# A change to a kernel

A Trainium2 kernel in raw Bass. Each change is traced through the code before it is run; then its result is given, and at the end why.

## The inputs

From the reference program:

~~~python
kernel_name = 'mk_prb_d1_jaxref_r4_92fa31'
~~~

The reference program's inputs, by name, type and shape:

~~~text
L0_attn_x: float32 [2, 1024, 512]
L0_attn_Wq: float32 [512, 512]
L0_attn_Wk: float32 [512, 512]
L0_attn_Wv: float32 [512, 512]
L0_attn_Wo: float32 [512, 512]
L0_ffn_router_weight: float32 [8, 512]
L0_ffn_e_score_correction_bias: float32 [8]
L0_ffn_gate_w: float32 [8, 352, 512]
L0_ffn_up_w: float32 [8, 352, 512]
L0_ffn_down_w: float32 [8, 512, 352]
L0_ffn_shared_gate_w: float32 [704, 512]
L0_ffn_shared_up_w: float32 [704, 512]
L0_ffn_shared_down_w: float32 [512, 704]
~~~

## The kernel

This version passes the check below. Parts that the changes do not touch are left out, as marked.

~~~python
import concourse.bass as bass
from concourse import mybir
from contextlib import ExitStack
# ... lines 4 to 9 stand in the diff
B, S, D = 2, 1024, 512
T = B * S
H, DK = 16, 32
P = 128
NT = T // P
KC = D // P
TBW = 512
# ... lines 17 to 23 stand in the diff
SCALE = DK ** -0.5
MASKED = -1e30
# ... lines 26 to 34 stand in the diff
            turn, at = divmod(c - lag, unroll)
            if isinstance(i, int):
                if 0 <= unroll * (i + turn) + at < count:
                    stage(i + turn, at)
            else:
                stage(i + turn, at)
    for i in range(min(first, last)):
        for c in range(unroll):
            step(i, c)
    if last > first:
# ... lines 45 to 68 stand in the diff
    def psum(name, shape):
        return ctx.enter_context(nc.psum_tensor(name, shape, F32))
# ... lines 71 to 77 stand in the diff
        x_tile = sbuf("x_tile", [P, U, D])
        stats = sbuf("stats", [P, U, 6])
        moments = sbuf("moments", [P, U, 2])
        var_eps = sbuf("var_eps", [P, U])
# ... lines 82 to 87 stand in the diff
        wv_hi = sbuf("wv_hi", [P, KC, D], F32R)
        wv_lo = sbuf("wv_lo", [P, KC, D], F32R)
        v_stage = sbuf("v_stage", [P, U, H, 2 * DK], F32R)
        ps_t = [psum(f"ps_t{n}", [P, KC, P]) for n in range(U)]
        ps_v = [psum(f"ps_v{n}", [P, D]) for n in range(U)]
        x_loaded = [sem(f"x_loaded{n}") for n in range(U)]
# ... lines 94 to 105 left out
        xn_ready = sem("xn_ready")
# ... lines 107 to 109 left out
        v_done = sem("v_done")
# ... lines 111 to 116 stand in the diff
                sp.dma_start(wv_raw[:, :, :], wv).then_inc(wv_loaded, 16)
                def load(i, c):
                    t = U * i + c
                    wait(sp, xn_ready, t - U + 1)
                    sp.dma_start(x_tile[:, c, :], x[bass.ds(t * P, P), :]).then_inc(x_loaded[c], 16)
                def save(i, c):
                    t = U * i + c
# ... lines 124 to 136 stand in the diff
            def _(pool):
                nc.gpsimd.memset(ident[:, :], 0.0).then_inc(ident_zeroed, 1)
                pool.wait_ge(ident_zeroed, 1)
                nc.gpsimd.affine_select(out=ident[:, :], in_=ident[:, :], compare_op=ALU.not_equal,
                                        fill=1.0, base=0, pattern=[[-1, P]],
                                        channel_multiplier=1).then_inc(ident_ready, 1)
            @block.vector
            def _(dve):
                def normalize(i, c):
# ... lines 146 to 152 left out
                    nc.vector.tensor_scalar(var_eps[:, c:c + 1], moments[:, c, 1:2], EPS, None,
                                            ALU.add).then_inc(var_ready, 1)
                def scale(i, c):
                    t = U * i + c
                    wait(dve, std_ready, t + 1)
# ... lines 158 to 163 stand in the diff
                def lo(i, c):
# ... lines 165 to 168 left out
                def v_lo(i, c):
                    t = U * i + c
                    wait(dve, v_hi_ready, t + 1)
                    v = v_stage[:, c]
# ... lines 173 to 178 stand in the diff
                pipeline(dve, NT, U, [(0, normalize), (0, scale), (1, lo), (2, v_lo)])
            @block.scalar
# ... lines 181 to 203 left out
            def _(pe):
                pe.wait_ge(ident_ready, 1)
                def transpose(i, c):
                    t = U * i + c
                    wait(pe, xn_ready, t + 1)
                    wait(pe, lo_ready, t - U + 1)
                    for k in range(KC):
                        last = nc.tensor.transpose(ps_t[c][:, k, :], xn[:, c, k * P:(k + 1) * P],
                                                   ident[:, :])
                    last.then_inc(transposed, 1)
                def multiply(i, c):
# ... lines 215 to 223 left out
                    last.then_inc(v_done, 1)
                def first_multiply(i, c):
                    if isinstance(i, int) and i == 0 and c == 0:
# ... lines 227 to 233 stand in the diff
        CH = 2 * D // P
# ... lines 235 to 237 left out
        stage_hi = sbuf("stage_hi", [P, U, T], F32R)
        stage_lo = sbuf("stage_lo", [P, U, T], F32R)
# ... lines 240 to 244 left out
        score = sbuf("score", [P, NT, E])
        biased = sbuf("biased", [P, NT, E])
        G = E // 2
        group = sbuf("group", [P, NT, G])
        beats = sbuf("beats", [P, NT, E])
# ... lines 250 to 258 stand in the diff
        bias_loaded = sem("bias_loaded")
# ... lines 260 to 267 left out
        q_done = sem("q_done")
# ... lines 269 to 274 stand in the diff
                sp.dma_start(r_raw[:, :, :], router).then_inc(r_loaded, 16)
                sp.dma_start(bias_b[:, 0, :], bias.rearrange("(a e) -> a e", a=1).broadcast_to([P, E])).then_inc(bias_loaded, 16)
                def load(i, c):
                    t = U * i + c
                    wait(sp, w_lo_ready, t - U + 1)
                    sp.dma_start(w_raw[:, c], wqk[bass.ds(t, 1)].rearrange("a p k m -> (a p) k m")
                                 ).then_inc(w_loaded[c], 16)
# ... lines 282 to 289 stand in the diff
            @block.scalar
            def _(act):
                act.wait_ge(r_loaded, 16)
                nc.scalar.activation(r_hi[:, :, :], r_raw[:, :, :], ACT.Copy).then_inc(r_hi_ready, 1)
# ... lines 294 to 313 left out
            def _(pe):
# ... lines 315 to 330 left out
                def multiply(i, c):
                    t = U * i + c
                    wait(pe, w_lo_ready, t + 1)
                    for n in range(NTB):
                        wait(pe, q_lo_ready, NTB * (t - 1) + n + 1)
                        j = 0
                        for k in range(KC):
                            for a, b in ((w_hi, xt_hi), (w_lo, xt_hi), (w_hi, xt_lo)):
                                last = nc.tensor.matmul(ps_q[n][:, :], a[:, c, k, :],
                                                        b[:, k, n * TBW:(n + 1) * TBW],
                                                        start=(j == 0), stop=(j == 3 * KC - 1))
# ... lines 342 to 347 stand in the diff
                nc.vector.tensor_tensor(r_lo[:, :, :], r_raw[:, :, :], r_hi[:, :, :].bitcast(F32),
# ... lines 349 to 364 left out
                def then(instruction):
                    steps[0] += 1
                    instruction.then_inc(routing, 1)
# ... lines 368 to 373 stand in the diff
# ... lines 374 to 394 left out
                for j in range(2):
# ... lines 396 to 412 stand in the diff
    STEPS = B * H * NB
    QT = S // P
    ROWS = 3 * DK
    VW = 2 * DK + 2
# ... lines 417 to 425 left out
        first = max(0, (kt - 4 * qb) * P)
# ... lines 427 to 429 left out
    with ExitStack() as ctx:
        sbuf, psum, sem = allocator(nc, ctx)
# ... lines 432 to 451 left out
        head_loaded = [sem(f"head_loaded{n}") for n in range(HS)]
        row_saved = [sem(f"row_saved{n}") for n in range(HS)]
# ... lines 454 to 459 stand in the diff
# ... lines 460 to 475 left out
        with nc.Block() as block:
            @block.sync
            def _(sp):
                def load_head(i, c):
# ... lines 480 to 488 left out
# ... lines 489 to 494 stand in the diff
                    sp.dma_start(row_dram[bass.ds(g, 1), :].rearrange("a (t q) -> (a t) q", t=QT),
                                 row_stage[:, c, :].bitcast(F32)).then_inc(row_saved[c], 16)
# ... lines 497 to 503 stand in the diff
                nc.gpsimd.memset(eye[:, :], 0.0).then_inc(consts_zeroed, 1)
                pool.wait_ge(consts_zeroed, 2)
# ... lines 506 to 612 left out
            def _(pe):
# ... lines 614 to 670 left out
                def turn_o(i, c):
# ... lines 672 to 681 left out
                    last.then_inc(o_turned, 1)
# ... lines 683 to 703 stand in the diff
# ... lines 704 to 706 left out
        y_done = sem("a_y_done")
        added = sem("a_added")
        with nc.Block() as block:
# ... lines 710 to 720 stand in the diff
                nc.scalar.activation(wo_hi[:, :, :], wo_raw[:, :, :], ACT.Copy).then_inc(wo_hi_ready, 1)
                def hi(i, c):
                    t = U * i + c
                    wait(act, turned, t + 1)
                    wait(act, y_done, t - U + 1)
                    nc.scalar.activation(a_hi[:, c], ps_t[c][:, :, :], ACT.Copy).then_inc(hi_ready, 1)
                pipeline(act, NT, U, [(0, hi)])
            @block.vector
            def _(dve):
# ... lines 730 to 736 stand in the diff
                    wait(dve, hi_ready, t + 1)
                    nc.vector.tensor_tensor(a_lo[:, c], ps_t[c][:, :, :], a_hi[:, c].bitcast(F32),
                                            ALU.subtract).then_inc(lo_ready, 1)
                def add(i, c):
# ... lines 741 to 751 stand in the diff
# ... lines 752 to 759 left out
                def multiply(i, c):
# ... lines 761 to 769 left out
# ... lines 770 to 780 stand in the diff
        g_hi = sbuf("g_hi", [P, U, KC, F], F32R)
# ... lines 782 to 786 left out
        silu = sbuf("silu", [P, 2, TBW])
        hid = sbuf("hid", [P, 1, TBW])
        hid_hi = sbuf("hid_hi", [P, NF, TBW], F32R)
        hid_lo = sbuf("hid_lo", [P, NF, TBW], F32R)
        ps_g = [psum(f"ps_g{n}", [P, TBW]) for n in range(2)]
        ps_u = [psum(f"ps_u{n}", [P, TBW]) for n in range(2)]
        ps_y = [psum(f"ps_y{n}", [P, D]) for n in range(4)]
# ... lines 794 to 798 left out
        silu_ready = sem("silu_ready")
        hid_ready = sem("hid_ready")
        hid_hi_ready = sem("hid_hi_ready")
        hid_lo_ready = sem("hid_lo_ready")
# ... lines 803 to 808 stand in the diff
            @block.sync
            def _(sp):
                def load(i, c):
                    e = U * i + c
                    wait(sp, w_lo_ready, 4 * e)
                    for raw, src in ((g_raw, gate), (u_raw, up)):
                        sp.dma_start(raw[:, :, :], src[bass.ds(e, 1)].rearrange("a p k f -> (a p) k f")
                                     ).then_inc(loaded, 16)
                    rows = down[bass.ds(e, 1)].rearrange("a f d -> (a f) d")
# ... lines 818 to 828 stand in the diff
# ... lines 829 to 831 left out
            def _(act):
# ... lines 833 to 838 left out
                def chunks(i, c, tb):
                    e = U * i + c
                    for k, (f0, w) in enumerate(FCH):
# ... lines 842 to 846 left out
                        wait(act, hid_ready, n + 1)
                        wait(act, y_done, 4 * (NTB * e + tb))
                        nc.scalar.activation(hid_hi[0:w, k, :], hid[0:w, 0, :], ACT.Copy).then_inc(hid_hi_ready, 1)
# ... lines 850 to 856 stand in the diff
# ... lines 857 to 860 left out
                def add(e, i, c, tb):
# ... lines 862 to 871 stand in the diff
                        for k, (f0, w) in enumerate(FCH):
# ... lines 873 to 877 left out
                            nc.vector.tensor_tensor(hid[0:w, 0, :], ps_u[s][0:w, :], silu[0:w, s, :],
                                                    ALU.mult).then_inc(hid_ready, 1)
                            wait(dve, hid_hi_ready, n + 1)
                            nc.vector.tensor_tensor(hid_lo[0:w, k, :], hid[0:w, 0, :],
# ... lines 882 to 888 stand in the diff
                    e = U * i + c
                    wait(pe, w_lo_ready, 4 * (e + 1))
                    for tb in range(NTB):
# ... lines 892 to 907 left out
                        for q in range(4):
# ... lines 909 to 911 left out
                            for k, (f0, w) in enumerate(FCH):
                                for a, b in ((hid_hi, d_hi), (hid_hi, d_lo), (hid_lo, d_hi)):
                                    last = nc.tensor.matmul(ps_y[q][:, :], a[0:w, k, q * P:(q + 1) * P],
                                                            b[0:w, c, k, :], start=(j == 0),
# ... lines 916 to 922 stand in the diff
    import numpy as np
    import concourse.bacc as bacc
    from concourse.bass_utils import run_bass_kernel_spmd
    def by_partition(w):
# ... lines 927 to 935 stand in the diff
        d=L0_ffn_down_w, sg=L0_ffn_shared_gate_w, su=L0_ffn_shared_up_w,
        sd=L0_ffn_shared_down_w).items()}
    arrays = {
        "x": a["x"].reshape(T, D),
        "wqk": np.concatenate([columns(a["wq"].T), columns(a["wk"].T)]),
        "wv": by_partition(a["wv"].T),
# ... lines 942 to 956 stand in the diff
~~~

## The check

Each version is built for the chip and then run in the instruction-level simulator with its race detector on. The run must end, and the outputs must be finite and agree with the reference within bounds. A version can fail by a data race, a semaphore race, a deadlock, NaN or inf, wrong values, a read of memory that it has not written, or a refusal by the build. The simulator fills memory that was never written with NaN and refuses most reads of bytes that still belong to an earlier tile. The race detector takes semaphore waits and drains, with what follows from them, as order. Queue order serves between TensorE's matmuls and transposes, except in the row-tile case below; on another engine it does not order a compute instruction's write after an earlier compute instruction's read, whatever the distance. It also counts as data races, when nothing orders them, two engines on one PSUM bank and 32-partition quadrant, reads included; two matmuls from different row tiles of one tiling mode into one bank and quadrant; and two Pool instructions in which different Q7 cores both read or both write the same 16 partitions, the cores being counted from each operand's start partition. A wait on an engine's compute instruction covers its earlier compute instructions. Most reads of SBUF or PSUM bytes last written under another tensor's name are refused, padding included.

## Change 1, to the kernel above

~~~diff
--- before.py
+++ after.py
@@ -4,6 +4,7 @@
 F32 = mybir.dt.float32
 F32R = mybir.dt.float32r
 BF16 = mybir.dt.bfloat16
+I32 = mybir.dt.int32
 ALU = mybir.AluOpType
 ACT = mybir.ActivationFunctionType
 AX = mybir.AxisListType
@@ -17,7 +18,8 @@
 NTB = T // TBW
 E, F = 8, 352
 NSH = 2
-NBLK = E + NSH
+NST = (2 * T + E * (P - 1)) // P
+NSLOT = NST * P
 FCH = [(0, 128), (128, 128), (256, 96)]
 EPS = 1e-5
 ROUTE_SCALE = 2.5
@@ -26,9 +28,9 @@
 def wait(eng, sem, value):
     if not (isinstance(value, int) and value <= 0):
         eng.wait_ge(sem, value)
-def pipeline(eng, count, unroll, stages):
+def pipeline(eng, count, unroll, stages, back=0):
     deepest = max(lag for lag, _ in stages)
-    first = max(1, -(-deepest // unroll))
+    first = max(1, -(-(deepest + back) // unroll))
     last = count // unroll
     def step(i, c):
         for lag, stage in stages:
@@ -45,24 +47,36 @@
         with eng.Fori(first, last) as i:
             for c in range(unroll):
                 step(i, c)
-    for c in range(deepest):
+    for c in range(count - unroll * last + deepest):
         step(last + c // unroll, c % unroll)
-def moe_attention_kernel(nc, x, wqk, wv, wo, router, bias, gate, up, down, out):
-    q_hi = nc.dram_tensor("qk_hi", [2 * D, T], F32, kind="Internal").ap()
-    q_lo = nc.dram_tensor("qk_lo", [2 * D, T], F32, kind="Internal").ap()
+def moe_attention_kernel(nc, x, wqk, wv, wo, router, bias, gate, up, down, sgate, sup, sdown, out):
+    qk_hi = nc.dram_tensor("qk_hi", [2 * D, T], F32, kind="Internal").ap()
+    qk_lo = nc.dram_tensor("qk_lo", [2 * D, T], F32, kind="Internal").ap()
     v_dram = nc.dram_tensor("v_heads", [H, P, NT, 2 * DK], F32, kind="Internal").ap()
     row_dram = nc.dram_tensor("max_rows", [2 * H, S], F32, kind="Internal").ap()
+    xn_dram = nc.dram_tensor("xn_rows", [T + P, D], F32, kind="Internal").ap()
+    slots_dram = nc.dram_tensor("slots", [NSLOT, 2], F32, kind="Internal").ap()
     with ExitStack() as ctx:
-        xt_hi = ctx.enter_context(nc.sbuf_tensor("xt_hi", [P, KC, T], F32R))
-        xt_lo = ctx.enter_context(nc.sbuf_tensor("xt_lo", [P, KC, T], F32R))
         ident = ctx.enter_context(nc.sbuf_tensor("ident", [P, P], F32))
-        cw = ctx.enter_context(nc.sbuf_tensor("cw", [P, NT, NBLK], F32))
-        norm_phase(nc, x, wv, xt_hi, xt_lo, ident, v_dram)
-        project_phase(nc, wqk, router, bias, xt_hi, xt_lo, ident, cw, q_hi, q_lo)
-        acc = ctx.enter_context(nc.sbuf_tensor("acc", [P, NT, D], F32))
-        attend_phase(nc, ident, q_hi, q_lo, v_dram, row_dram, acc)
-        out_phase(nc, x, wo, ident, acc)
-        ffn_phase(nc, gate, up, down, xt_hi, xt_lo, cw, acc, out)
+        slot_of = ctx.enter_context(nc.sbuf_tensor("slot_of", [P, NT, 2], I32))
+        entry = ctx.enter_context(nc.sbuf_tensor("entry", [P, NT, 2, 2], F32))
+        slot_table = ctx.enter_context(nc.sbuf_tensor("slot_table", [P, NST, 2], F32))
+        expert_of = ctx.enter_context(nc.sbuf_tensor("expert_of", [P, NST], I32))
+        with nc.sbuf_tensor("xt_hi", [P, KC, T], F32R) as xt_hi, \
+                nc.sbuf_tensor("xt_lo", [P, KC, T], F32R) as xt_lo:
+            norm_phase(nc, x, wv, xt_hi, xt_lo, ident, v_dram, xn_dram, out)
+            project_phase(nc, wqk, router, bias, xt_hi, xt_lo, ident, slot_of, entry, slot_table,
+                          expert_of, qk_hi, qk_lo)
+            shared_phase(nc, x, sgate, sup, sdown, xt_hi, xt_lo, slot_of, entry, slot_table,
+                         slots_dram, out)
+        g_sb = ctx.enter_context(nc.sbuf_tensor("g_sb", [P, E * KC, F], F32))
+        u_sb = ctx.enter_context(nc.sbuf_tensor("u_sb", [P, E * KC, F], F32))
+        with nc.sbuf_tensor("attended", [P, NT, D], F32) as attended:
+            attend_phase(nc, ident, qk_hi, qk_lo, v_dram, row_dram, gate, up, g_sb, u_sb, attended)
+            with nc.sbuf_tensor("d_sb", [P, E * len(FCH), D], F32) as d_sb:
+                out_phase(nc, wo, down, ident, attended, d_sb, out)
+                routed_phase(nc, ident, g_sb, u_sb, d_sb, slot_table, expert_of, xn_dram, attended,
+                             out)
 def allocator(nc, ctx):
     def sbuf(name, shape, dt=F32):
         return ctx.enter_context(nc.sbuf_tensor(name, shape, dt))
@@ -71,7 +85,7 @@
     def sem(name):
         return ctx.enter_context(nc.semaphore(name))
     return sbuf, psum, sem
-def norm_phase(nc, x, wv, xt_hi, xt_lo, ident, v_dram):
+def norm_phase(nc, x, wv, xt_hi, xt_lo, ident, v_dram, xn_dram, out):
     with ExitStack() as ctx:
         sbuf, psum, sem = allocator(nc, ctx)
         U = 2
@@ -82,6 +96,7 @@
         std = sbuf("std", [P, U])
         rstd = sbuf("rstd", [P, U])
         xn = sbuf("xn", [P, U, D])
+        zeros = sbuf("zeros", [P, D])
         tile_hi = sbuf("tile_hi", [P, U, KC, P], F32R)
         tile_lo = sbuf("tile_lo", [P, U, KC, P], F32R)
         wv_raw = sbuf("wv_raw", [P, KC, D])
@@ -111,6 +126,9 @@
         v_hi_ready = sem("v_hi_ready")
         v_lo_ready = sem("v_lo_ready")
         passed = sem("passed")
+        xn_stored = [sem(f"xn_stored{n}") for n in range(U)]
+        zeros_ready = sem("zeros_ready")
+        zeros_stored = sem("zeros_stored")
         with nc.Block() as block:
             @block.sync
             def _(sp):
@@ -124,13 +142,22 @@
                     wait(sp, lo_ready, t + 1)
                     sp.dma_start(xt_hi[:, :, bass.ds(t * P, P)].bitcast(F32), tile_hi[:, c].bitcast(F32)).then_inc(xt_saved[c], 16)
                     sp.dma_start(xt_lo[:, :, bass.ds(t * P, P)].bitcast(F32), tile_lo[:, c].bitcast(F32)).then_inc(xt_saved[c], 16)
+                def store_xn(i, c):
+                    t = U * i + c
+                    wait(sp, xn_ready, t + 1)
+                    sp.dma_start(xn_dram[bass.ds(t * P, P), :], xn[:, c, :]).then_inc(xn_stored[c], 16)
                 def store_v(i, c):
                     t = U * i + c
                     wait(sp, v_lo_ready, t + 1)
                     sp.dma_start(v_dram[:, :, bass.ds(t, 1), :].rearrange("h p t d -> p h (t d)"),
                                  v_stage[:, c].bitcast(F32)).then_inc(v_stored[c], 16)
-                pipeline(sp, NT, U, [(0, load), (2, save), (3, store_v)])
+                sp.wait_ge(zeros_ready, 1)
+                sp.dma_start(xn_dram[T:, :], zeros[:, :]).then_inc(zeros_stored, 16)
+                sp.dma_start(out[T:, :], zeros[:, :]).then_inc(zeros_stored, 16)
+                pipeline(sp, NT, U, [(0, load), (1, store_xn), (2, save), (3, store_v)])
+                sp.wait_ge(zeros_stored, 32)
                 for n in range(U):
+                    sp.wait_ge(xn_stored[n], 16 * (NT // U))
                     sp.wait_ge(v_stored[n], 16 * (NT // U))
                     sp.wait_ge(xt_saved[n], 32 * (NT // U))
             @block.gpsimd
@@ -158,6 +185,7 @@
                     nc.vector.reciprocal(rstd[:, c:c + 1], std[:, c:c + 1]).then_inc(rstd_ready, 1)
                     wait(dve, rstd_ready, t + 1)
                     wait(dve, transposed, t - U + 1)
+                    wait(dve, xn_stored[c], 16 * i)
                     nc.vector.tensor_scalar(xn[:, c, :], x_tile[:, c, :], moments[:, c, 0:1],
                                             rstd[:, c:c + 1], ALU.subtract,
                                             ALU.mult).then_inc(xn_ready, 1)
@@ -173,6 +201,7 @@
                     nc.vector.tensor_tensor(v[:, :, DK:], ps_v[c][:, :].rearrange("p (h d) -> p h d", h=H),
                                             v[:, :, 0:DK].bitcast(F32),
                                             ALU.subtract).then_inc(v_lo_ready, 1)
+                nc.vector.memset(zeros[:, :], 0.0).then_inc(zeros_ready, 1)
                 dve.wait_ge(wv_hi_ready, 1)
                 nc.vector.tensor_tensor(wv_lo[:, :, :], wv_raw[:, :, :], wv_hi[:, :, :].bitcast(F32),
                                         ALU.subtract).then_inc(wv_lo_ready, 1)
@@ -227,7 +256,8 @@
                         pe.wait_ge(wv_lo_ready, 1)
                     multiply(i, c)
                 pipeline(pe, NT, U, [(0, transpose), (1, first_multiply)])
-def project_phase(nc, wqk, router, bias, xt_hi, xt_lo, ident, cw, q_hi, q_lo):
+def project_phase(nc, wqk, router, bias, xt_hi, xt_lo, ident, slot_of, entry, slot_table,
+                  expert_of, qk_hi, qk_lo):
     with ExitStack() as ctx:
         sbuf, psum, sem = allocator(nc, ctx)
         U = 2
@@ -250,9 +280,26 @@
         rank = sbuf("rank", [P, NT, E])
         chosen = sbuf("chosen", [P, NT, E])
         total = sbuf("total", [P, NT])
+        weight = sbuf("weight", [P, NT, E])
+        earlier = sbuf("earlier", [P, P])
+        ones = sbuf("ones", [P, P])
+        tile_no = sbuf("tile_no", [P, NST, 1])
+        pads = sbuf("pads", [P, 1], I32)
+        tokens = sbuf("tokens", [P, NT], I32)
+        tile_int = sbuf("tile_int", [P, NST], I32)
+        n_tiles = sbuf("n_tiles", [P, 1, E])
+        first_tile = sbuf("first_tile", [P, 1, E])
+        over = sbuf("over", [P, E, NT])
+        started = sbuf("started", [P, NST, E])
+        expert_f = sbuf("expert_f", [P, NST])
+        slot = sbuf("slot", [P, NT, E])
+        slot_a = sbuf("slot_a", [P, NT])
+        slot_b = sbuf("slot_b", [P, NT])
         ps_q = [psum(f"ps_q{n}", [P, TBW]) for n in range(NTB)]
         ps_r = psum("ps_r", [P, TBW])
         ps_s = psum("ps_s", [P, NT, E])
+        ps_rank = psum("ps_rank", [P, NT, E])
+        ps_count = psum("ps_count", [P, 1, E])
         w_loaded = [sem(f"w_loaded{n}") for n in range(U)]
         stored = [sem(f"stored{n}") for n in range(U)]
         r_loaded = sem("r_loaded")
@@ -269,6 +316,10 @@
         q_hi_ready = sem("q_hi_ready")
         q_lo_ready = sem("q_lo_ready")
         routing = sem("routing")
+        consts_zeroed = sem("r_consts_zeroed")
+        consts_ready = sem("r_consts_ready")
+        chosen_ready = sem("chosen_ready")
+        ranks_done = sem("ranks_done")
         with nc.Block() as block:
             @block.sync
             def _(sp):
@@ -282,8 +333,8 @@
                 def store(i, c):
                     t = U * i + c
                     wait(sp, q_lo_ready, NTB * (t + 1))
-                    sp.dma_start(q_hi[bass.ds(t * P, P), :], stage_hi[:, c].bitcast(F32)).then_inc(stored[c], 16)
-                    sp.dma_start(q_lo[bass.ds(t * P, P), :], stage_lo[:, c].bitcast(F32)).then_inc(stored[c], 16)
+                    sp.dma_start(qk_hi[bass.ds(t * P, P), :], stage_hi[:, c].bitcast(F32)).then_inc(stored[c], 16)
+                    sp.dma_start(qk_lo[bass.ds(t * P, P), :], stage_lo[:, c].bitcast(F32)).then_inc(stored[c], 16)
                 pipeline(sp, CH, U, [(0, load), (2, store)])
                 for n in range(U):
                     sp.wait_ge(stored[n], 32 * (CH // U))
@@ -342,6 +393,34 @@
                                 j += 1
                         last.then_inc(q_done, 1)
                 pipeline(pe, CH, U, [(0, multiply)])
+                pe.wait_ge(chosen_ready, 1)
+                pe.wait_ge(consts_ready, 5)
+                nc.tensor.matmul(ps_rank[:, :, :], earlier[:, :], chosen[:, :, :], start=True,
+                                 stop=False)
+                for t in range(NT - 1):
+                    later = NT - 1 - t
+                    nc.tensor.matmul(ps_rank[:, t + 1:, :], ones[:, :],
+                                     chosen[:, t:t + 1, :].broadcast_to([P, later, E]),
+                                     start=False, stop=(t == NT - 2))
+                for t in range(NT):
+                    last = nc.tensor.matmul(ps_count[:, :, :], ones[:, :], chosen[:, t:t + 1, :],
+                                            start=(t == 0), stop=(t == NT - 1))
+                last.then_inc(ranks_done, 1)
+            @block.gpsimd
+            def _(pool):
+                nc.gpsimd.memset(ones[:, :], 1.0).then_inc(consts_zeroed, 1)
+                pool.wait_ge(consts_zeroed, 1)
+                nc.gpsimd.affine_select(out=earlier[:, :], in_=ones[:, :], compare_op=ALU.is_gt,
+                                        fill=0.0, base=0, pattern=[[1, P]],
+                                        channel_multiplier=-1).then_inc(consts_ready, 1)
+                nc.gpsimd.iota(tokens[:, :], pattern=[[P, NT]], base=0,
+                               channel_multiplier=1).then_inc(consts_ready, 1)
+                nc.gpsimd.iota(tile_int[:, :], pattern=[[1, NST]], base=0,
+                               channel_multiplier=0).then_inc(consts_ready, 1)
+                nc.gpsimd.iota(pads[:, :], pattern=[[0, 1]], base=T,
+                               channel_multiplier=1).then_inc(consts_ready, 1)
+                pool.wait_ge(consts_ready, 4)
+                nc.gpsimd.tensor_copy(tile_no[:, :, 0], tile_int[:, :]).then_inc(consts_ready, 1)
             @block.vector
             def _(dve):
                 dve.wait_ge(r_hi_ready, 1)
@@ -368,6 +447,8 @@
                     dve.wait_ge(routing, steps[0])
                 def each(ap, n):
                     return ap.broadcast_to([P, NT, n])
+                def column(ap):
+                    return ap[:, :].rearrange("p (t a) -> p t a", a=1)
                 def top2(value, n, flag):
                     for e in range(n):
                         other = value[:, :, e:e + 1]
@@ -396,17 +477,58 @@
                     then(nc.vector.tensor_tensor(pairs[:, :, :, j], pairs[:, :, :, j],
                                                  group[:, :, :], ALU.mult))
                 top2(biased, E, chosen[:, :, :])
-                then(nc.vector.tensor_tensor(chosen[:, :, :], chosen[:, :, :], score[:, :, :],
+                dve.sem_inc(chosen_ready, 1)
+                then(nc.vector.tensor_tensor(weight[:, :, :], chosen[:, :, :], score[:, :, :],
                                              ALU.mult))
-                then(nc.vector.reduce_sum(total[:, :], chosen[:, :, :], AX.X))
+                then(nc.vector.reduce_sum(total[:, :], weight[:, :, :], AX.X))
                 then(nc.vector.tensor_scalar(total[:, :], total[:, :], 1e-20, None, ALU.add))
                 then(nc.vector.reciprocal(total[:, :], total[:, :]))
                 then(nc.vector.tensor_scalar(total[:, :], total[:, :], ROUTE_SCALE, None, ALU.mult))
-                then(nc.vector.tensor_tensor(cw[:, :, 0:E], chosen[:, :, :],
-                                             total[:, :].rearrange("p (t a) -> p t a", a=1)
-                                             .broadcast_to([P, NT, E]), ALU.mult))
-                then(nc.vector.memset(cw[:, :, E:], 1.0))
-def attend_phase(nc, ident, q_hi, q_lo, v_dram, row_dram, attended):
+                then(nc.vector.tensor_tensor(weight[:, :, :], weight[:, :, :], each(column(total), E),
+                                             ALU.mult))
+                dve.wait_ge(ranks_done, 1)
+                dve.wait_ge(consts_ready, 5)
+                then(nc.vector.tensor_scalar(total[:, :], tile_no[:, 0:NT, 0], float(P), None,
+                                             ALU.mult))
+                then(nc.vector.tensor_tensor(
+                    over[:, :, :], ps_count[:, :, :].rearrange("p a e -> p e a")
+                    .broadcast_to([P, E, NT]),
+                    total[:, :].rearrange("p (a t) -> p a t", a=1).broadcast_to([P, E, NT]),
+                    ALU.is_gt))
+                then(nc.vector.reduce_sum(n_tiles[:, 0, :], over[:, :, :], AX.X))
+                then(nc.vector.memset(first_tile[:, :, 0:1], 0.0))
+                for e in range(1, E):
+                    then(nc.vector.tensor_tensor(first_tile[:, :, e:e + 1], first_tile[:, :, e - 1:e],
+                                                 n_tiles[:, :, e - 1:e], ALU.add))
+                then(nc.vector.tensor_tensor(started[:, :, :], tile_no[:, :, :]
+                                             .broadcast_to([P, NST, E]),
+                                             first_tile[:, :, :].broadcast_to([P, NST, E]),
+                                             ALU.is_ge))
+                then(nc.vector.reduce_sum(expert_f[:, :], started[:, :, :], AX.X))
+                then(nc.vector.tensor_scalar(expert_f[:, :], expert_f[:, :], -1.0, None, ALU.add))
+                then(nc.vector.tensor_copy(expert_of[:, :], expert_f[:, :]))
+                then(nc.vector.tensor_scalar(first_tile[:, :, :], first_tile[:, :, :], float(P), None,
+                                             ALU.mult))
+                then(nc.vector.tensor_tensor(slot[:, :, :], ps_rank[:, :, :],
+                                             first_tile[:, :, :].broadcast_to([P, NT, E]), ALU.add))
+                for fill, pick, into in ((-1.0, ALU.max, slot_b), (float(NSLOT), ALU.min, slot_a)):
+                    then(nc.vector.tensor_scalar(rank[:, :, :], slot[:, :, :], -fill, None, ALU.add))
+                    then(nc.vector.tensor_tensor(rank[:, :, :], rank[:, :, :], chosen[:, :, :],
+                                                 ALU.mult))
+                    then(nc.vector.tensor_scalar(rank[:, :, :], rank[:, :, :], fill, None, ALU.add))
+                    then(nc.vector.tensor_reduce(into[:, :], rank[:, :, :], AX.X, pick))
+                for n, of in enumerate((slot_a, slot_b)):
+                    then(nc.vector.tensor_tensor(beats[:, :, :], slot[:, :, :], each(column(of), E),
+                                                 ALU.is_equal))
+                    then(nc.vector.tensor_tensor(beats[:, :, :], beats[:, :, :], weight[:, :, :],
+                                                 ALU.mult))
+                    then(nc.vector.reduce_sum(entry[:, :, n, 1], beats[:, :, :], AX.X))
+                    then(nc.vector.tensor_copy(slot_of[:, :, n], of[:, :]))
+                    then(nc.vector.tensor_copy(entry[:, :, n, 0].bitcast(I32), tokens[:, :]))
+                then(nc.vector.memset(slot_table[:, :, 1], 0.0))
+                then(nc.vector.tensor_copy(slot_table[:, :, 0].bitcast(I32),
+                                           pads[:, :].broadcast_to([P, NST])))
+def attend_phase(nc, ident, q_hi, q_lo, v_dram, row_dram, gate, up, g_sb, u_sb, attended):
     HS = 4
     NB = 12
     U = HS * NB
@@ -454,6 +576,7 @@
         row_loaded = [sem(f"row_loaded{n}") for n in range(HS)]
         consts_ready = sem("consts_ready")
         consts_zeroed = sem("consts_zeroed")
+        experts_loaded = sem("experts_loaded")
         m_done = sem("m_done")
         m_read = sem("m_read")
         max_ready = sem("max_ready")
@@ -489,6 +612,11 @@
                     sp.dma_start(vs[:, c, :, 0:2 * DK].bitcast(F32),
                                  v_dram[bass.ds(h, 1), :, b * QT:(b + 1) * QT, :]
                                  .rearrange("h p t d -> (h p) t d")).then_inc(head_loaded[c], 16)
+                def load_experts(i, c):
+                    g = HS * i + c
+                    for dst, src in ((g_sb, gate), (u_sb, up)):
+                        sp.dma_start(dst[:, bass.ds(g, 1), :], src[bass.ds(g, 1)]
+                                     .rearrange("a p f -> p a f")).then_inc(experts_loaded, 16)
                 def save_row(i, c):
                     g = HS * i + c
                     wait(sp, row_ready, g + 1)
@@ -497,7 +625,9 @@
                     wait(sp, row_saved[c], 16 * (i + 1))
                     sp.dma_start(qs[ROWS:ROWS + 1, c, :].bitcast(F32), row_dram[bass.ds(g, 1), :]
                                  ).then_inc(row_loaded[c], 16)
-                pipeline(sp, B * H, HS, [(0, load_head), (2, save_row)])
+                pipeline(sp, B * H, HS, [(0, load_head), (1, load_experts), (2, save_row)])
+                assert E * KC == B * H
+                sp.wait_ge(experts_loaded, 32 * E * KC)
             @block.gpsimd
             def _(pool):
                 nc.gpsimd.memset(late[:, :], 0.0).then_inc(consts_zeroed, 1)
@@ -683,21 +813,25 @@
                 pipeline(pe, STEPS, U, [(0, maximum),
                                                 (AHEAD, score), (AHEAD + 3, value), (AHEAD + 6, turn_o),
                                                 (NB + 1, turn_row)])
-def out_phase(nc, x, wo, ident, acc):
+def out_phase(nc, wo, down, ident, attended, d_sb, out):
     with ExitStack() as ctx:
         sbuf, psum, sem = allocator(nc, ctx)
         U = 2
-        wo_raw = sbuf("wo_raw", [P, KC, D])
+        work = sbuf("work", [P, 2 * U, D])
+        wo_raw = work
         wo_hi = sbuf("wo_hi", [P, KC, D], F32R)
         wo_lo = sbuf("wo_lo", [P, KC, D], F32R)
-        x_tile = sbuf("x_res", [P, U, D])
-        a_tile = sbuf("a_tile", [P, U, D])
+        x_tile = work[:, 0:U, :]
+        a_tile = work[:, U:2 * U, :]
+        y_tile = sbuf("y_tile", [P, U, D])
         a_hi = sbuf("a_hi", [P, U, KC, P], F32R)
         a_lo = sbuf("a_lo", [P, U, KC, P], F32R)
         ps_t = [psum(f"ps_at{n}", [P, KC, P]) for n in range(U)]
         ps_y = [psum(f"ps_ay{n}", [P, D]) for n in range(U)]
         x_loaded = [sem(f"xr_loaded{n}") for n in range(U)]
+        y_stored = [sem(f"y_stored{n}") for n in range(U)]
         wo_loaded = sem("wo_loaded")
+        down_loaded = sem("down_loaded")
         wo_hi_ready = sem("wo_hi_ready")
         wo_lo_ready = sem("wo_lo_ready")
         tile_ready = sem("a_tile_ready")
@@ -710,11 +844,26 @@
             @block.sync
             def _(sp):
                 sp.dma_start(wo_raw[:, :, :], wo).then_inc(wo_loaded, 16)
+                TAIL = FCH[-1][1]
+                for e in range(E):
+                    at = len(FCH) * e
+                    sp.dma_start(d_sb[:, at:at + 2, :], down[e, 0:2 * P, :]
+                                 .rearrange("(k p) d -> p k d", p=P)).then_inc(down_loaded, 16)
+                    sp.dma_start(d_sb[0:TAIL, at + 2, :], down[e, 2 * P:F, :]
+                                 ).then_inc(down_loaded, 16)
+                sp.wait_ge(wo_lo_ready, 1)
                 def load(i, c):
                     t = U * i + c
                     wait(sp, added, t - U + 1)
-                    sp.dma_start(x_tile[:, c, :], x[bass.ds(t * P, P), :]).then_inc(x_loaded[c], 16)
-                pipeline(sp, NT, U, [(0, load)])
+                    sp.dma_start(x_tile[:, c, :], out[bass.ds(t * P, P), :]).then_inc(x_loaded[c], 16)
+                def store(i, c):
+                    t = U * i + c
+                    wait(sp, added, t + 1)
+                    sp.dma_start(out[bass.ds(t * P, P), :], y_tile[:, c, :]).then_inc(y_stored[c], 16)
+                pipeline(sp, NT, U, [(0, load), (3, store)])
+                sp.wait_ge(down_loaded, 32 * E)
+                for n in range(U):
+                    sp.wait_ge(y_stored[n], 16 * (NT // U))
             @block.scalar
             def _(act):
                 act.wait_ge(wo_loaded, 16)
@@ -730,7 +879,7 @@
                 def copy(i, c):
                     t = U * i + c
                     wait(dve, turned, t - U + 1)
-                    nc.vector.tensor_copy(a_tile[:, c, :], acc[:, bass.ds(t, 1), :]
+                    nc.vector.tensor_copy(a_tile[:, c, :], attended[:, bass.ds(t, 1), :]
                                           .rearrange("p a d -> p (a d)")).then_inc(tile_ready, 1)
                 def lo(i, c):
                     t = U * i + c
@@ -741,11 +890,13 @@
                     t = U * i + c
                     wait(dve, y_done, t + 1)
                     wait(dve, x_loaded[c], 16 * (i + 1))
-                    nc.vector.tensor_tensor(acc[:, bass.ds(t, 1), :].rearrange("p a d -> p (a d)"),
-                                            ps_y[c][:, :], x_tile[:, c, :], ALU.add).then_inc(added, 1)
+                    wait(dve, y_stored[c], 16 * i)
+                    nc.vector.tensor_tensor(y_tile[:, c, :], ps_y[c][:, :], x_tile[:, c, :],
+                                            ALU.add).then_inc(added, 1)
                 dve.wait_ge(wo_hi_ready, 1)
                 nc.vector.tensor_tensor(wo_lo[:, :, :], wo_raw[:, :, :], wo_hi[:, :, :].bitcast(F32),
                                         ALU.subtract).then_inc(wo_lo_ready, 1)
+                dve.wait_ge(wo_lo_ready, 1)
                 pipeline(dve, NT, U, [(0, copy), (1, lo), (2, add)])
             @block.tensor
             def _(pe):
@@ -770,11 +921,12 @@
                     last.then_inc(y_done, 1)
                 pe.wait_ge(wo_lo_ready, 1)
                 pipeline(pe, NT, U, [(0, turn), (1, multiply)])
-def ffn_phase(nc, gate, up, down, xt_hi, xt_lo, cw, acc, out):
+def shared_phase(nc, x, gate, up, down, xt_hi, xt_lo, slot_of, entry, slot_table, slots_dram, out):
     with ExitStack() as ctx:
         sbuf, psum, sem = allocator(nc, ctx)
         U = 2
         NF = len(FCH)
+        acc = sbuf("acc", [P, NT, D])
         g_raw = sbuf("g_raw", [P, KC, F])
         u_raw = sbuf("u_raw", [P, KC, F])
         d_raw = sbuf("d_raw", [P, NF, D])
@@ -803,6 +955,10 @@
         y_done = sem("y_done")
         added = sem("added")
         stored = sem("out_stored")
+        x_loaded = sem("acc_loaded")
+        pads_stored = sem("pads_stored")
+        entries_stored = sem("entries_stored")
+        table_loaded = sem("table_loaded")
         WEIGHTS = ((g_raw, g_hi, g_lo), (u_raw, u_hi, u_lo), (d_raw, d_hi, d_lo))
         TAIL = FCH[-1][1]
         with nc.Block() as block:
@@ -818,11 +974,28 @@
                     sp.dma_start(d_raw[:, 0:2, :], rows[0:2 * P, :].rearrange("(k p) d -> p k d", p=P)
                                  ).then_inc(loaded, 16)
                     sp.dma_start(d_raw[0:TAIL, 2, :], rows[2 * P:F, :]).then_inc(loaded, 16)
-                pipeline(sp, NBLK, U, [(0, load)])
-                sp.wait_ge(added, NBLK * NT)
+                sp.dma_start(slots_dram.rearrange("(j p) a -> p j a", p=P), slot_table[:, :, :]
+                             ).then_inc(pads_stored, 16)
+                sp.dma_start(acc[:, :, :], x.rearrange("(t p) d -> p t d", p=P)).then_inc(x_loaded, 16)
+                pipeline(sp, NSH, U, [(0, load)])
+                sp.wait_ge(added, NSH * NT)
                 for t in range(NT):
                     sp.dma_start(out[t * P:(t + 1) * P, :], acc[:, t, :]).then_inc(stored, 16)
                 sp.wait_ge(stored, 16 * NT)
+            @block.gpsimd
+            def _(pool):
+                pool.wait_ge(pads_stored, 16)
+                n = 0
+                for t in range(NT):
+                    for k in range(2):
+                        nc.gpsimd.indirect_dma_start(
+                            slots_dram, bass.IndirectOffsetOnAxis(slot_of[:, t, k:k + 1], 0),
+                            entry[:, t, k, :], None).then_inc(entries_stored, 16)
+                        n += 16
+                pool.wait_ge(entries_stored, n)
+                pool.dma_start(slot_table[:, :, :], slots_dram.rearrange("(j p) a -> p j a", p=P)
+                               ).then_inc(table_loaded, 16)
+                pool.wait_ge(table_loaded, 16)
             def weight_parts(c):
                 for raw, hi, lo in WEIGHTS[:2]:
                     yield raw[:, :, :], hi[:, c], lo[:, c]
@@ -850,7 +1023,7 @@
                 def block_e(i, c):
                     for tb in range(NTB):
                         chunks(i, c, tb)
-                pipeline(act, NBLK, U, [(0, split), (1, block_e)])
+                pipeline(act, NSH, U, [(0, split), (1, block_e)])
             @block.vector
             def _(dve):
                 def split(i, c):
@@ -862,10 +1035,9 @@
                     for q in range(4):
                         t = 4 * tb + q
                         wait(dve, y_done, NT * e + t + 1)
-                        nc.vector.scalar_tensor_tensor(out=acc[:, t, :], in0=ps_y[q][:, :],
-                                                       scalar=cw[:, t, bass.ds(e, 1)],
-                                                       in1=acc[:, t, :], op0=ALU.mult,
-                                                       op1=ALU.add).then_inc(added, 1)
+                        wait(dve, added, NT * (e - 1) + t + 1)
+                        nc.vector.tensor_tensor(acc[:, t, :], ps_y[q][:, :], acc[:, t, :],
+                                                ALU.add).then_inc(added, 1)
                 def block_e(i, c):
                     e = U * i + c
                     for tb in range(NTB):
@@ -882,7 +1054,8 @@
                                                     hid_hi[0:w, k, :].bitcast(F32),
                                                     ALU.subtract).then_inc(hid_lo_ready, 1)
                         add(e, i, c, tb)
-                pipeline(dve, NBLK, U, [(0, split), (1, block_e)])
+                dve.wait_ge(x_loaded, 16)
+                pipeline(dve, NSH, U, [(0, split), (1, block_e)])
             @block.tensor
             def _(pe):
                 def block_e(i, c):
@@ -916,7 +1089,144 @@
                                                             stop=(j == 3 * NF - 1))
                                     j += 1
                             last.then_inc(y_done, 1)
-                pipeline(pe, NBLK, U, [(0, block_e)])
+                pipeline(pe, NSH, U, [(0, block_e)])
+def routed_phase(nc, ident, g_sb, u_sb, d_sb, slot_table, expert_of, xn_dram, work, out):
+    with ExitStack() as ctx:
+        sbuf, psum, sem = allocator(nc, ctx)
+        U = 4
+        NF = len(FCH)
+        rows = sbuf("rows", [P, U], I32)
+        xg = work[:, 0:U, :]
+        y = work[:, U:2 * U, :]
+        xg_t = work[:, 2 * U:3 * U, :].rearrange("p u (k t) -> p u k t", k=KC)
+        silu = sbuf("silu_r", [P, U, F])
+        hid = sbuf("hid_r", [P, U, F])
+        hid_t = sbuf("hid_t", [P, U, NF, P])
+        ps_t = psum("ps_xt", [P, KC, P])
+        ps_g = [psum(f"ps_rg{n}", [P, TBW]) for n in range(2)]
+        ps_u = [psum(f"ps_ru{n}", [P, TBW]) for n in range(2)]
+        ps_h = psum("ps_ht", [P, NF, P])
+        ps_y = [psum(f"ps_ry{n}", [P, D]) for n in range(2)]
+        rows_ready = sem("rows_ready")
+        gathered = [sem(f"gathered{n}") for n in range(U)]
+        x_turned = sem("x_turned")
+        x_ready = sem("x_ready")
+        gu_done = sem("gu_done")
+        silu_ready = sem("rsilu_ready")
+        hid_ready = sem("rhid_ready")
+        h_turned = sem("h_turned")
+        h_ready = sem("h_ready")
+        y_done = sem("ry_done")
+        y_ready = sem("y_ready")
+        scattered = sem("scattered")
+        passed = sem("r_passed")
+        with nc.Block() as block:
+            @block.gpsimd
+            def _(pool):
+                def gather(i, c):
+                    j = U * i + c
+                    wait(pool, x_turned, j - U + 1)
+                    wait(pool, rows_ready, j + 1)
+                    pool.sem_inc(passed, 1)
+                    nc.gpsimd.indirect_dma_start(
+                        xg[:, c, :], None, xn_dram,
+                        bass.IndirectOffsetOnAxis(rows[:, c:c + 1], 0)).then_inc(gathered[c], 16)
+                def scatter(i, c):
+                    j = U * i + c
+                    wait(pool, scattered, 16 * j)
+                    wait(pool, y_ready, j + 1)
+                    pool.sem_inc(passed, 1)
+                    nc.gpsimd.indirect_dma_start(
+                        out, bass.IndirectOffsetOnAxis(rows[:, c:c + 1], 0), y[:, c, :], None,
+                        compute_op=ALU.add).then_inc(scattered, 16)
+                pipeline(pool, NST, U, [(0, gather), (U - 1, scatter)])
+                pool.wait_ge(scattered, 16 * NST)
+            @block.scalar
+            def _(act):
+                def turn_x(i, c):
+                    j = U * i + c
+                    wait(act, x_turned, j + 1)
+                    wait(act, gu_done, j - U + 1)
+                    nc.scalar.activation(xg_t[:, c], ps_t[:, :, :], ACT.Copy).then_inc(x_ready, 1)
+                def gate_unit(i, c):
+                    j = U * i + c
+                    wait(act, gu_done, j + 1)
+                    wait(act, hid_ready, j - U + 1)
+                    nc.scalar.activation(silu[:, c, :], ps_g[c % 2][:, 0:F], ACT.Silu
+                                         ).then_inc(silu_ready, 1)
+                pipeline(act, NST, U, [(0, turn_x), (1, gate_unit)], back=U)
+            @block.vector
+            def _(dve):
+                def row_numbers(i, c):
+                    j = U * i + c
+                    wait(dve, scattered, 16 * (j - U + 1))
+                    nc.vector.tensor_copy(rows[:, c:c + 1],
+                                          slot_table[:, bass.ds(j, 1), 0].bitcast(I32)
+                                          ).then_inc(rows_ready, 1)
+                def hidden(i, c):
+                    j = U * i + c
+                    wait(dve, silu_ready, j + 1)
+                    wait(dve, h_turned, j - U + 1)
+                    nc.vector.tensor_tensor(hid[:, c, :], ps_u[c % 2][:, 0:F], silu[:, c, :],
+                                            ALU.mult).then_inc(hid_ready, 1)
+                def turn_h(i, c):
+                    j = U * i + c
+                    wait(dve, h_turned, j + 1)
+                    wait(dve, y_done, j - U + 1)
+                    nc.vector.tensor_copy(hid_t[:, c, 0:2, :], ps_h[:, 0:2, :]).then_inc(h_ready, 1)
+                    w = FCH[-1][1]
+                    nc.vector.tensor_copy(hid_t[0:w, c, 2, :], ps_h[0:w, 2, :]).then_inc(h_ready, 1)
+                def weigh(i, c):
+                    j = U * i + c
+                    wait(dve, y_done, j + 1)
+                    wait(dve, scattered, 16 * (j - U + 1))
+                    nc.vector.tensor_scalar(y[:, c, :], ps_y[c % 2][:, :],
+                                            slot_table[:, bass.ds(j, 1), 1], None,
+                                            ALU.mult).then_inc(y_ready, 1)
+                pipeline(dve, NST, U, [(0, row_numbers), (1, hidden), (2, turn_h), (2, weigh)], back=U)
+            @block.tensor
+            def _(pe):
+                def turn_x(i, c):
+                    j = U * i + c
+                    wait(pe, gathered[c], 16 * (i + 1))
+                    wait(pe, x_ready, j)
+                    for k in range(KC):
+                        last = nc.tensor.transpose(ps_t[:, k, :], xg[:, c, k * P:(k + 1) * P],
+                                                   ident[:, :])
+                    last.then_inc(x_turned, 1)
+                def expert(j):
+                    return pe.value_load(expert_of[0:1, bass.ds(j, 1)], min_val=0, max_val=E - 1)
+                def gate_up(i, c):
+                    j = U * i + c
+                    e = expert(j)
+                    wait(pe, x_ready, j + 1)
+                    wait(pe, hid_ready, j - 1)
+                    for ps, w in ((ps_g, g_sb), (ps_u, u_sb)):
+                        for k in range(KC):
+                            last = nc.tensor.matmul(
+                                ps[c % 2][:, 0:F], xg_t[:, c, k, :],
+                                w[:, bass.ds(e * KC + k, 1), :].rearrange("p a f -> p (a f)"),
+                                start=(k == 0), stop=(k == KC - 1))
+                    last.then_inc(gu_done, 1)
+                def turn_h(i, c):
+                    j = U * i + c
+                    wait(pe, hid_ready, j + 1)
+                    wait(pe, h_ready, 2 * j)
+                    for k, (f0, w) in enumerate(FCH):
+                        last = nc.tensor.transpose(ps_h[0:w, k, :], hid[:, c, f0:f0 + w], ident[:, :])
+                    last.then_inc(h_turned, 1)
+                def down(i, c):
+                    j = U * i + c
+                    e = expert(j)
+                    wait(pe, h_ready, 2 * (j + 1))
+                    wait(pe, y_ready, j - 1)
+                    for k, (f0, w) in enumerate(FCH):
+                        last = nc.tensor.matmul(
+                            ps_y[c % 2][:, :], hid_t[0:w, c, k, :],
+                            d_sb[0:w, bass.ds(e * NF + k, 1), :].rearrange("p a d -> p (a d)"),
+                            start=(k == 0), stop=(k == NF - 1))
+                    last.then_inc(y_done, 1)
+                pipeline(pe, NST, U, [(2, turn_h), (0, turn_x), (1, gate_up), (2, down)], back=U)
 def kernel(L0_attn_x, L0_attn_Wq, L0_attn_Wk, L0_attn_Wv, L0_attn_Wo, L0_ffn_router_weight,
            L0_ffn_e_score_correction_bias, L0_ffn_gate_w, L0_ffn_up_w, L0_ffn_down_w,
            L0_ffn_shared_gate_w, L0_ffn_shared_up_w, L0_ffn_shared_down_w):
@@ -927,9 +1237,10 @@
         return w.reshape(KC, P, -1).transpose(1, 0, 2)
     def columns(w):
         return w.reshape(KC, P, D // P, P).transpose(2, 1, 0, 3)
-    def expert_in(w, shared):
-        w = np.concatenate([w, shared.reshape(NSH, F, D)])
-        return w.reshape(NBLK, F, KC, P).transpose(0, 3, 2, 1)
+    def blocks_in(w):
+        return w.reshape(-1, F, KC, P).transpose(0, 3, 2, 1)
+    def pieces_in(w):
+        return w.reshape(E, F, KC, P).transpose(0, 2, 3, 1).reshape(E * KC, P, F)
     a = {k: np.asarray(v) for k, v in dict(
         x=L0_attn_x, wq=L0_attn_Wq, wk=L0_attn_Wk, wv=L0_attn_Wv, wo=L0_attn_Wo,
         r=L0_ffn_router_weight, b=L0_ffn_e_score_correction_bias, g=L0_ffn_gate_w, u=L0_ffn_up_w,
@@ -942,15 +1253,18 @@
         "wo": by_partition(a["wo"].T),
         "router": by_partition(a["r"].T),
         "bias": a["b"],
-        "gate": expert_in(a["g"], a["sg"]),
-        "up": expert_in(a["u"], a["su"]),
-        "down": np.concatenate([a["d"].transpose(0, 2, 1), a["sd"].T.reshape(NSH, F, D)]),
+        "gate": pieces_in(a["g"]),
+        "up": pieces_in(a["u"]),
+        "down": a["d"].transpose(0, 2, 1),
+        "sgate": blocks_in(a["sg"]),
+        "sup": blocks_in(a["su"]),
+        "sdown": a["sd"].T.reshape(NSH, F, D),
     }
     arrays = {k: np.ascontiguousarray(v) for k, v in arrays.items()}
     nc = bacc.Bacc("TRN2", target_bir_lowering=False, num_devices=1)
     ins = [nc.dram_tensor(f"in_{k}", v.shape, mybir.dt.from_np(v.dtype), kind="ExternalInput").ap()
            for k, v in arrays.items()]
-    out = nc.dram_tensor("out", [T, D], F32, kind="ExternalOutput").ap()
+    out = nc.dram_tensor("out", [T + P, D], F32, kind="ExternalOutput").ap()
     moe_attention_kernel(nc, *ins, out)
     r = run_bass_kernel_spmd(nc, [{f"in_{k}": v for k, v in arrays.items()}], core_ids=[0])
-    return r.results[0]["out"].reshape(B, S, D)
+    return r.results[0]["out"][:T].reshape(B, S, D)
~~~

### Trace

1. Hunks in order.
 - Constants: I32, NST = (4096 + 8·127)//128 = 5112//128 = 39, NSLOT = 4992.
 - `pipeline`: `back`, and a tail for counts that do not divide.
 - Main: new DRAM `xn_rows`, `slots`; new SBUF `slot_of`, `entry`, `slot_table`, `expert_of`, `g_sb`, `u_sb`, `d_sb`; `xt_*` scoped.
 - norm: `zeros`, `store_xn`.
 - project: rank matmuls, Pool constants, slot arithmetic, PSUM `ps_rank`, `ps_count`.
 - attend: `load_experts`. out_phase: `work` alias, `y_tile`, reads and writes `out`.
 - shared_phase: NSH blocks, slot scatter. routed_phase: new. Host: new layouts, `out` [T+P, D].

2. `pipeline`. Count 39, unroll 4: `last` = 9, so the Fori ends at j = 35. PE and DVE: `first` = ceil(6/4) = 2, tail of 3+2 = 5 steps. c = 4 gives step(10, 0), lag 2: divmod(-2,4) = (-1,2), j = 38. Lag 0 there is 40, skipped. Pool: `first` = 1, tail 6, lag 3 ends at 38. In the loops the smallest wait is Pool's `j - U + 1` = 1 at j = 4; no register value goes negative. For NSH = 2 the tail reproduces e = 1 once.

3. norm, SP against DVE. `wait(dve, xn_stored[c], 16 * i)` makes scale(t) need store_xn(t-2), issued in SP step t-1. Before it on SP stand load(t-1) (xn_ready t-2), save(t-4) (lo_ready t-3) and store_v(t-5). DVE ran lo(t-4) in step t-3 and v_lo(t-5) in step t-3. No cycle. load(t) follows save(t-3) and store_v(t-4), both fed by DVE step t-2. One store per slot is in flight, so the counts are sound. `zeros` is memset first on DVE, before anything DVE waits for, so `sp.wait_ge(zeros_ready, 1)` clears.

4. project: can `ranks_done` deadlock? DVE waits for PE, which ends its multiply pipeline first and there waits on `q_lo_ready`. The routing code closes the function: the removed `memset(cw...)` is followed directly by `def attend_phase`, so any DVE q_lo pipeline stands earlier, in left-out lines. `dve.sem_inc(chosen_ready, 1)` follows a `then`, whose `dve.wait_ge(routing, steps[0])` makes completion precede the increment. `chosen` is not rewritten later; the product goes to `weight`.

5. Ranks. `earlier[p, i]` keeps 1 where i - p > 0, so the matmul sums partitions below the token. Tile t is then added to `ps_rank[:, t + 1:, :]`. The first matmul has start=True over all 128 columns, the later ones accumulate: the Trainium skill on PSUM says such writes add where the bit is set. `ps_count` opens after the rank group has ended, so its clearing harms nothing even in a shared bank. Banks: 4+1+1+1+1 = 8 if each tensor takes one. Pool constants: waits at 1, 4 and 5 each cover all earlier increments.

6. Slot arithmetic. `over` counts t with count > 128t, giving ceil(count/128), at most 16 = NT. `first_tile` is the exclusive sum. `expert_f` = started − 1 lies in 0..7, empty experts being passed over. slot_b: (slot+1)·chosen − 1, max. slot_a: (slot−4992)·chosen + 4992, min. Could an unchosen expert's slot equal slot_a? Yes, when a count is a multiple of 128, but its `weight` is 0, so the sum holds. `total` is reused only after `weight` was scaled, behind `then`.

7. Slot scatter. Pads go to `slots_dram` first (`pads_stored` 16). 32 scatters share `entries_stored`, whose only wait is the full 512. Targets are unique slots, so nothing overlaps. The reload overwrites `slot_table` after its reader finished. Pad rows are T + p by partition, hence distinct in a tile.

8. shared adds: `wait(dve, added, NT * (e - 1) + t + 1)` is ≤ 0 for e = 0, and t+1 for e = 1. `x_loaded` precedes the first. `out` stores follow added = 32.

9. attend: g runs 0..31 = E·KC − 1; the single wait is 32·32 = 1024 = all 64 loads. The phase gains about 24 KiB net; its own buffers are left out, so no total can be formed.

10. out_phase space: g_sb 45056 + u_sb 45056 + d_sb 49152 + attended 32768 = 172032. Local: work 8192, wo_hi 8192, wo_lo 8192, y_tile 4096, a_hi 4096, a_lo 4096 = 36864. Small: 512+128+256+312+156 = 1364. Sum 210260 against about 212,800 (about 208 KiB, from the Trainium skill on SBUF): about 2,500 bytes free.

11. out_phase alias. wo_raw's readers are ACT (covered by `wo_hi_ready`) and DVE. SP and DVE both wait `wo_lo_ready` before writing `work`; same tensor name throughout. add(t) needs store(t-2), in SP step t+1 behind load(t+1), which needs added ≥ t. No cycle. Each row is loaded before its store, through x_loaded and added.

12. routed, order. DVE step s: row_numbers(s), hidden(s-1), turn_h(s-2), weigh(s-2). PE: turn_h(s-2), turn_x(s), gate_up(s-1), down(s-2). row_numbers(s) needs scatter(s-4), Pool step s-1, fed by weigh(s-4) in DVE step s-2 and behind gather(s-1), fed by row_numbers(s-1). turn_x(s) needs row_numbers(s), which precedes hidden(s-1) that waits for gate_up(s-1). PE turn_h(s-2) needs hidden(s-2), step s-1. down(s-2) needs DVE turn_h(s-2), which precedes weigh(s-2). ACT turn_x(s), gate_unit(s-1) follow the same order. It ends, tail included.

13. routed, banks: 1+2+2+1+2 = 8. `ps_t`: PE waits x_ready j. `ps_h`: h_ready 2j. `ps_g`/`ps_u`: hid_ready j−1 means hidden(j-2) done, which itself followed silu(j-2). `ps_y`: y_ready j−1. Parity c%2 equals j%2.

14. routed, SBUF slots of four: xg by x_turned, xg_t by gu_done, silu by hid_ready, hid by h_turned, hid_t by y_done, y and rows by scattered; each at j−3, meaning item j−4 finished. Rows 96..127 of the third piece are neither written nor read: `hid_t[0:w]`, `d_sb[0:w]`.

15. Accumulating scatter. The Trainium skill on DMA warns that repeated indices lose additions and that overlapping accumulates are lost. Within a tile one expert gives distinct tokens, and pads are distinct; between tiles `wait(pool, scattered, 16 * j)` demands full completion. Rows T.. of `out` and `xn_dram` were zeroed. Accumulate from Pool is the permitted engine. Host layouts match: pieces_in puts e·KC+k first.

16. Weighing: no fault remains in the printed lines. The riskiest access is the accumulate into `out`, closed by `wait(pool, scattered, 16 * j)`. Residual doubt is attend's unseen space and builder limits. The forecast is a pass.

Verdict before the run: it passes the check (chance of passing: 79 in 100).

### Result

The version passed the check.

## Why change 1 passed

A near version deadlocked:

~~~text
DeadlockException: Deadlock detected!
simulate(): machine quiescent with 49 timeline(s) still parked — deadlock:
  core 0 I-1307: parked on SemWait { wait: SyncWait { sync_type: semaphore, id: 152, ant_name: Some("ffn_w_lo"), wait_mode: sem_ge_imm, wait_value: Some(4), wait_reg: None }, receive_overhead_ns: 0 }
  core 0 I-1440: parked on SemWait { wait: SyncWait { sync_type: semaphore, id: 150, ant_name: Some("ffn_loaded"), wait_mode: sem_ge_imm, wait_value: Some(128), wait_reg: None }, receive_overhead_ns: 8 }
[cut]
~~~

From that version to this one:

~~~diff
--- before.py
+++ after.py
@@ -29,7 +29,7 @@
     if not (isinstance(value, int) and value <= 0):
         eng.wait_ge(sem, value)
-def pipeline(eng, count, unroll, stages):
+def pipeline(eng, count, unroll, stages, back=0):
     deepest = max(lag for lag, _ in stages)
-    first = max(1, -(-deepest // unroll))
+    first = max(1, -(-(deepest + back) // unroll))
     last = count // unroll
     def step(i, c):
@@ -977,6 +977,6 @@
                 sp.dma_start(slots_dram.rearrange("(j p) a -> p j a", p=P), slot_table[:, :, :]
                              ).then_inc(pads_stored, 16)
+                sp.dma_start(acc[:, :, :], x.rearrange("(t p) d -> p t d", p=P)).then_inc(x_loaded, 16)
                 pipeline(sp, NSH, U, [(0, load)])
-                sp.dma_start(acc[:, :, :], x.rearrange("(t p) d -> p t d", p=P)).then_inc(x_loaded, 16)
                 sp.wait_ge(added, NSH * NT)
                 for t in range(NT):
@@ -1155,5 +1155,5 @@
                     nc.scalar.activation(silu[:, c, :], ps_g[c % 2][:, 0:F], ACT.Silu
                                          ).then_inc(silu_ready, 1)
-                pipeline(act, NST, U, [(0, turn_x), (1, gate_unit)])
+                pipeline(act, NST, U, [(0, turn_x), (1, gate_unit)], back=U)
             @block.vector
             def _(dve):
@@ -1184,5 +1184,5 @@
                                             slot_table[:, bass.ds(j, 1), 1], None,
                                             ALU.mult).then_inc(y_ready, 1)
-                pipeline(dve, NST, U, [(0, row_numbers), (1, hidden), (2, turn_h), (2, weigh)])
+                pipeline(dve, NST, U, [(0, row_numbers), (1, hidden), (2, turn_h), (2, weigh)], back=U)
             @block.tensor
             def _(pe):
@@ -1227,5 +1227,5 @@
                             start=(k == 0), stop=(k == NF - 1))
                     last.then_inc(y_done, 1)
-                pipeline(pe, NST, U, [(2, turn_h), (0, turn_x), (1, gate_up), (2, down)])
+                pipeline(pe, NST, U, [(2, turn_h), (0, turn_x), (1, gate_up), (2, down)], back=U)
 def kernel(L0_attn_x, L0_attn_Wq, L0_attn_Wk, L0_attn_Wv, L0_attn_Wo, L0_ffn_router_weight,
            L0_ffn_e_score_correction_bias, L0_ffn_gate_w, L0_ffn_up_w, L0_ffn_down_w,
~~~

The easiest break is in `shared_phase`. DVE starts with `dve.wait_ge(x_loaded, 16)`, ahead of its whole pipeline, `split` included. `w_lo_ready` is counted for each expert block, and `split` appears to be what raises it; its body is left out.

SP's `load` contains `wait(sp, w_lo_ready, 4 * e)`, so load(1) waits for 4. The line that keeps this sound is `sp.dma_start(acc[:, :, :], ...).then_inc(x_loaded, 16)`, printed before `pipeline(sp, NSH, U, [(0, load)])`. That DMA is issued before SP can block, so DVE is released.

The near version issued the same DMA after the pipeline. SP then stopped in load(1), DVE waited for an `x_loaded` that SP had not yet issued, and nothing raised `w_lo_ready`.

The message fits. I-1307 is parked on `ffn_w_lo` at 4, which is likely SP's load(1) or PE's first block, since both wait for 4. I-1440 is parked on `ffn_loaded` at 128. One block issues four DMAs, or 64, so 128 needs the second block's loads; the waiter is likely ACT. The rest of the list is cut.

The deciding rule is the order of one engine's instruction stream: an engine's later instruction cannot run while its own earlier wait is unmet.

The trace in hindsight. The pass was forecast, but the shared phase's start order was not examined. Step 8 says only "`x_loaded` precedes the first": true, yet it does not ask whether SP can issue that DMA before its own `w_lo_ready` wait. The near version's deadlock lies exactly there.

Recounted: `first` 2 and a tail of 5 on PE and DVE, 1024 for the expert loads, 210260 bytes with about 2,500 free, and eight banks in `routed_phase`.

Step 4 rested on left-out DVE lines and step 9 on unseen space. The pass settles both, along with the doubt in step 16 about builder limits. For the chip these remain not run.

To carry over. When a new load gates an engine's whole pipeline, check that the issuing queue reaches that load before any wait that the gated engine must satisfy.
